# A change to a kernel

A Trainium2 kernel in raw Bass. Each change is traced through the code before it is run; then its result is given, and at the end why.

## The inputs

The reference program's inputs, by name, type and shape:

~~~text
x: float32 [16, 512, 640]
ctx_2048: float32 [16, 512, 1024]
L0_xattn_to_q_w: float32 [640, 640]
L0_xattn_to_k_w: float32 [1024, 640]
L0_xattn_to_v_w: float32 [1024, 640]
L0_xattn_to_k_object_w: float32 [1024, 640]
L0_xattn_to_v_object_w: float32 [1024, 640]
L0_xattn_to_k_others_w: float32 [1024, 640]
L0_xattn_to_v_others_w: float32 [1024, 640]
L0_xattn_to_k_ip_w: float32 [1024, 640]
L0_xattn_to_v_ip_w: float32 [1024, 640]
L0_xattn_to_out_w: float32 [640, 640]
L0_xattn_to_out_b: float32 [640]
~~~

## The kernel

This version passes the check below. Parts that the changes do not touch are left out, as marked.

~~~python
import math
from collections import namedtuple
from contextlib import ExitStack
import concourse.bass as bass
from concourse import mybir
ALU = mybir.AluOpType
ACT = mybir.ActivationFunctionType
AX_X = mybir.AxisListType.X
F32 = mybir.dt.float32
F32R = mybir.dt.float32r
BATCH = 16
TOK = 512
CH = 640
CTX = 1024
HD = 32
P = 128
QC = CH // P
CC = CTX // P
HPU = P // HD
N_TXT, N_OBJ, N_OTH = 77, 4, 4
SMALL = N_TXT + N_OBJ + N_OTH
# ... lines 22 to 24 left out
HI, LO = 0, 1
PASSES = ((HI, HI), (HI, LO), (LO, HI))
IPN = TOK - SMALL + 1
REST_B = BATCH // 2
REST_N = REST_B * REST
TXT_BATCHES = ((0, 5), (5, 10), (10, 13), (13, 16))
TXT_ROWS = ((0, 384), (384, 768), (768, 1024), (1024, 1232))
TXT = len(TXT_BATCHES)
V_TXT = (2, 3, 0, 1)
RUNS = TXT + BATCH
# ... lines 35 to 41 stand in the diff
A11, A12, S4, A22, S1, S2, S3 = range(OPS)
B11, B21, B22, T4, T1, T2, T3 = range(OPS)
PRODUCT_ORDER = (0, 5, 6, 4, 1, 3, 2)
# ... lines 45 to 53 left out
HR = 9
PR = 8
STEPS = 8
QT = TOK // P
KT = TOK // P
PAIRS = HPU * QT // 2
ITEMS = HPU * KT
DUOS = ITEMS // 2
ROWS_S = 3 * HD
TURN = 2 * GROUPS * HPU
ROWS_ST = ROWS_S + 2 * GROUPS
BLOCKS = ((HI, HI), (LO, HI), (HI, LO))
IP = GROUPS - 1
PARTS = ((0, HPU // 2), (HPU // 2, HPU))
PAIRS_UPTO = [2 * to for _, to in PARTS]
PRODUCTS = QC * len(PASSES)
# ... lines 70 to 73 left out
X_EARLY = 3
Y_LAG = 9
Y_SLOT = 5
# ... lines 77 to 89 stand in the diff
PeOps = namedtuple("PeOps", "queries scores rest")
ActOps = namedtuple("ActOps", "rows rest")
DveOps = namedtuple("DveOps", "set_rows keep_queries rows rest")
def attention(nc, d):
    def sem(name):
        return nc.alloc_semaphore(name)
    def at(name, shape, dt, offset):
        return nc.alloc_sbuf_tensor_at(name, shape, dt, offset=offset)
    def size(shape):
        return 4 * math.prod(shape[1:])
# ... lines 100 to 103 left out
    def above(name, shape, dt):
        nonlocal low
        low += size(shape)
        return at(name, shape, dt, low - size(shape))
    pack, values_shape = [P, HPU, TOK], [P, KT, P]
    top, low = nc.sbuf_usable_end // P * P, -(-nc.sbuf_base // P) * P
# ... lines 110 to 122 left out
    q_second, k_second = below("qpack1", pack, F32R), below("kpack1", pack, F32R)
    from_second_packs = top
    qpack = [q_first, q_second] + [below(f"qpack{r}", pack, F32R) for r in range(2, QKR)]
# ... lines 126 to 136 stand in the diff
    st_ps = nc.alloc_psum_tensor("st_ps", [P, 2, 512], F32)
    om_ps = nc.alloc_psum_tensor("om_ps", [P, 2, 512], F32)
    o_ps, m_ps = om_ps[:, 0, :], om_ps[:, 1, :]
    const_in = sem("const_in")
# ... lines 141 to 144 left out
    x_read = sem("x_read")
    rows_in, rows_set = sem("rows_in"), sem("rows_set")
    q_acc, q_hi, q_lo = sem("q_acc"), sem("q_hi"), sem("q_lo")
# ... lines 148 to 153 stand in the diff
    row_max = sem("row_max")
    sm_sub = sem("sm_sub")
    sm_exp = sem("sm_exp")
# ... lines 157 to 197 left out
    def sync_ops(sp):
# ... lines 199 to 217 left out
        def pack_queries(u):
            r = u % QKR
            if u >= QKR:
                sp.wait_ge(st_done, DUOS * (u - QKR + 1))
            sp.wait_ge(q_lo, u + 1)
            for n, (part, _) in enumerate(BLOCKS):
                sp.dma_start(qpack[r][n * HD:(n + 1) * HD, :, :].bitcast(F32), q_out[:, part, :].bitcast(F32)).then_inc(q_packed[r], 16)
# ... lines 225 to 253 left out
                sp.dma_start(output_rows(w), d["xT"][b, rows, :]).then_inc(res_last[w - LAST], 16)
        def first_values():
            load_values(0)
# ... lines 257 to 264 stand in the diff
            sp.dma_start(small_rows, d["group_rows"]).then_inc(rows_in, 16)
        def slot(w):
            if w <= TAIL and unit(w - Y_SLOT):
# ... lines 268 to 277 left out
            if w == TAIL + 1:
                load_residual(w - Y_SLOT + 2)
            if w == TAIL + 2:
# ... lines 281 to 288 stand in the diff
                load_residual(w - Y_SLOT + 1)
            if w == TAIL + 1:
                store_output(w - Y_SLOT + 1)
# ... lines 292 to 305 left out
            sp.wait_ge(y_last, 16 * QC)
        return SyncOps(load_rows, pack_keys, pack_queries, first_values, first_lse, rest)
# ... lines 308 to 314 stand in the diff
        def split_wo(c):
            pool.wait_ge(wo_in[c], 16)
            nc.gpsimd.tensor_copy(wo[:, HI, c, :], wo_raw[:, c, :]).then_inc(w_hi, 1)
            pool.wait_ge(w_hi, c + 1)
            nc.gpsimd.tensor_tensor(wo[:, LO, c, :], wo_raw[:, c, :], wo[:, HI, c, :].bitcast(F32),
                                    ALU.subtract).then_inc(w_lo, 1)
        def split_x(m, c):
            pool.wait_ge(x_in[c], 16 * (m // QC))
            nc.gpsimd.tensor_copy(xs[:, HI, c, :], x_raw[:, c, :]).then_inc(x_hi, 1)
            pool.wait_ge(x_hi, m - QC + c + 1)
            nc.gpsimd.tensor_tensor(xs[:, LO, c, :], x_raw[:, c, :], xs[:, HI, c, :].bitcast(F32),
                                    ALU.subtract).then_inc(x_lo, 1)
        def less_max(u, h):
# ... lines 328 to 330 left out
            nc.gpsimd.tensor_tensor(txt, txt, over_keys(m_txt, N_TXT), ALU.add).then_inc(sm_sub, 1)
            nc.gpsimd.tensor_tensor(two, two, over_keys(m_two, N_OBJ), ALU.add).then_inc(sm_sub, 1)
# ... lines 333 to 355 left out
    def pe_ops(pe):
        def scores(u, p):
# ... lines 358 to 363 left out
            for z in range(2):
                t = t0 + z
                last = nc.tensor.matmul(s_ps[:, n % 2, z, :], qpack[r][0:ROWS_S, j, t * P:(t + 1) * P],
                                        kpack[r][0:ROWS_S, j, :], start=True, stop=True)
            last.then_inc(s_done, 1)
        def scores_t(u, duo):
# ... lines 370 to 380 left out
            for z in range(2):
                kt, j = (2 * duo + z) // HPU, (2 * duo + z) % HPU
                last = nc.tensor.matmul(transposed(u, duo)[:, z, :], kpack[r][0:ROWS_ST, j, kt * P:(kt + 1) * P],
                                        qpack[r][0:ROWS_ST, j, :], start=True, stop=True)
            last.then_inc(st_done, 1)
        def values(u, kt):
# ... lines 387 to 392 left out
            for j in range(HPU):
                last = nc.tensor.matmul(o_ps[j * HD:(j + 1) * HD, :], vt[r][:, kt, j * HD:(j + 1) * HD],
                                        probs[:, (ITEMS * u + HPU * kt + j) % PR, :], start=(kt == 0), stop=(kt == KT - 1))
            last.then_inc(pv_done, 1)
        def queries(u, products):
# ... lines 398 to 403 stand in the diff
            for n in products:
                c, (pw, px) = n // len(PASSES), PASSES[n % len(PASSES)]
                if u > 0 and u % QC == 0 and n % len(PASSES) == 0:
                    pe.wait_ge(x_lo, u - QC + c + 1)
                last = nc.tensor.matmul(m_ps[:, :], wq[:, pw, c, cols], xs[:, px, c, :], start=(n == 0),
                                        stop=(n == PRODUCTS - 1))
                if u % QC == QC - 1 and n % len(PASSES) == len(PASSES) - 1 and c < QC - 1:
                    last.then_inc(x_read, 1)
            if products[-1] == PRODUCTS - 1:
                last.then_inc(q_acc, 1)
        def output(w, products):
            if products[0] == 0:
                if w == 0:
                    pe.wait_ge(w_lo, QC)
                if unit(w + Y_LAG - 1):
                    pe.wait_ge(q_lo, w + Y_LAG)
                elif w > 0:
                    pe.wait_ge(y_added, w)
            cols = slice(w % QC * P, (w % QC + 1) * P)
            for n in products:
# ... lines 424 to 426 left out
                last = nc.tensor.matmul(m_ps[:, :], wo[:, pw, z, cols], heads[:, (w // QC * QC + z) % HR, po, :],
                                        start=(n == 0), stop=(n == PRODUCTS - 1))
            if products[-1] == PRODUCTS - 1:
                last.then_inc(y_done, 1)
        def output_chunk(w, z):
            pe.wait_ge(o_lo, LAST + z + 1)
            if z == 0:
                if w < LAST + 2:
                    pe.wait_ge(s_exp, PAIRS * UNITS)
# ... lines 436 to 442 left out
        def output_last(w):
            pe.wait_ge(o_lo, UNITS)
            for n, (pw, po) in enumerate(PASSES):
# ... lines 446 to 451 stand in the diff
            if k in q_at:
                if unit(w + 4):
                    queries(w + 4, range(*q_at[k]))
# ... lines 455 to 461 stand in the diff
                    values(w - 1, 2)
                    values(w - 1, 3)
# ... lines 464 to 469 stand in the diff
                    scores(u, p)
                products_at(w, k, Q_BEHIND_FIRST if alone else Q_BEHIND, Y_BEHIND)
# ... lines 472 to 495 left out
        return PeOps(queries, scores, rest)
    def act_ops(act):
# ... lines 498 to 503 stand in the diff
            at = (ITEMS * u + x) % PR
            nc.scalar.activation(probs[:, at:at + 2, :], transposed(u, duo), ACT.Exp).then_inc(p_done, 1)
        def ip_sums(u, p):
            j, t0, n, r = p // 2, 2 * (p % 2), PAIRS * u + p, u % VR
            act.wait_ge(s_max, 2 * (n + 1))
            for z in range(2):
                t = t0 + z
                last = nc.scalar.activation(s_ps[:, n % 2, z, SMALL:TOK], s_ps[:, n % 2, z, SMALL:TOK], ACT.Exp,
                                            bias=negmax[:, r, IP, j, t:t + 1],
                                            accum_out=sums[:, r, IP, j, t:t + 1])
            last.then_inc(s_exp, 1)
        def small_exp(u, h):
            act.wait_ge(sm_sub, 4 * u + 2 * (h + 1))
            part = small[:, QT * PARTS[h][0]:QT * PARTS[h][1], :]
            nc.scalar.activation(part, part, ACT.Exp).then_inc(sm_exp, 1)
# ... lines 519 to 551 left out
    def dve_ops(dve):
# ... lines 553 to 580 left out
        def neg_lse(u):
            hi, lo = (neglse2[:, :, part, :, :].rearrange("p t g j -> p g j t") for part in (HI, LO))
            dve.wait_ge(ln_done, u + 1)
            nc.vector.tensor_tensor(neglse[:, :, :, :], negmax[:, u % VR, :, :, :], logs[:, :, :, :],
                                    ALU.subtract).then_inc(lse_step, 1)
            dve.wait_ge(lse_step, 3 * u + 1)
            nc.vector.tensor_copy(hi, neglse[:, :, :, :]).then_inc(lse_step, 1)
            dve.wait_ge(lse_step, 3 * u + 2)
            nc.vector.tensor_tensor(lo, neglse[:, :, :, :], hi.bitcast(F32), ALU.subtract).then_inc(lse_step, 1)
# ... lines 590 to 594 left out
        def keep_queries(u):
            dve.wait_ge(q_acc, u + 1)
            if u > 0:
                dve.wait_ge(q_packed[(u - 1) % QKR], 16 * len(BLOCKS) * use(u - 1, QKR))
            nc.vector.tensor_scalar(q_out[:, HI, :], m_ps[:, :], SCALE, None, ALU.mult).then_inc(q_hi, 1)
            dve.wait_ge(q_hi, u + 1)
# ... lines 601 to 606 stand in the diff
                dve.wait_ge(y_done, (u - HR) // QC * QC + QC)
            nc.vector.tensor_copy(heads[:, u % HR, HI, :], o_ps[:, :]).then_inc(o_hi, 1)
        def heads_lo(u):
            dve.wait_ge(o_hi, u + 1)
            nc.vector.tensor_tensor(heads[:, u % HR, LO, :], o_ps[:, :], heads[:, u % HR, HI, :].bitcast(F32),
                                    ALU.subtract).then_inc(o_lo, 1)
        def add_output(w):
            if w == 0:
                dve.wait_ge(const_in, 16)
# ... lines 616 to 623 left out
        def slot(w):
            for k in range(STEPS):
# ... lines 626 to 632 left out
                if k == 0:
                    if unit(w + 1):
                        small_sums(w + 1, 1)
                    if w > LAST + Y_SLOT:
                        add_output(w - Y_SLOT - 1)
                if k == 1 and unit(w + 2):
                    small_max(w + 2, 0)
# ... lines 640 to 645 stand in the diff
                        turn_lse(w + 1)
                    if w < LATE and unit(w - Y_SLOT):
                        add_output(w - Y_SLOT + max(w - TAIL, 0))
# ... lines 649 to 652 left out
        def first_rows(m, k):
# ... lines 654 to 661 left out
            if k in (2, 5) and unit(m - 2):
                small_max(m - 2, k // 5)
# ... lines 664 to 675 stand in the diff
    wq, wq_raw, xs, x_raw = att.wq, att.wq_raw, att.xs, att.x_raw
    v_ps, k_ps, t_ps = att.s_ps, att.st_ps, att.om_ps
    def sem(name):
        return nc.alloc_semaphore(name)
    def at(name, shape, dt, offset):
        return nc.alloc_sbuf_tensor_at(name, shape, dt, offset=offset)
    def size(*shape):
        return 4 * math.prod(shape)
    def both(name, shape, offset):
# ... lines 685 to 701 stand in the diff
    w_small = [at(f"w_small{h}", [P, CC, CH], F32, in_halves + h * size(CC, CH)) for h in range(2)]
    in_c_small = in_halves + 2 * size(CC, CH)
    c_small = at("c_small", [P, CC, 2 * N_SM], F32, in_c_small)
    s_rows = at("s_rows", [P, CH], F32, in_c_small + size(CC, 2 * N_SM))
    eye = at("eye", [P, P], F32, in_c_small + size(CC, 2 * N_SM) + size(CH))
    assert in_c_small + size(CC, 2 * N_SM) + size(CH) + size(P) <= end
# ... lines 708 to 715 stand in the diff
    a21 = at("a21_raw", [P, CC2, CH2], F32, in_parts)
# ... lines 717 to 725 stand in the diff
    c_in = [[sem(f"c_in{b}_{n}") for n in range(CC)] for b in range(2)]
    half_in = [sem(f"half_in{h}") for h in range(2)]
# ... lines 728 to 733 left out
    piece_hi, piece_lo = sem("piece_hi"), sem("piece_lo")
    a_sum, t_sum = sem("a_sum"), sem("t_sum")
    k_acc, k_hi, k_lo, k_fill = sem("k_acc"), sem("k_hi"), sem("k_lo"), sem("k_fill")
    v_acc, v_sb = sem("v_acc"), sem("v_sb")
    g_acc, g_first, g_add, g_whole = sem("g_acc"), sem("g_first"), sem("g_add"), sem("g_whole")
    s_acc, s_sb = sem("s_acc"), sem("s_sb")
    t_done, ks_hi, ks_lo = sem("t_done"), sem("ks_hi"), sem("ks_lo")
# ... lines 741 to 746 stand in the diff
        return first - first % 2, last + last % 2
    K_LOAD = list(range(TXT)) + [TXT + 2 + b for b in range(BATCH)]
    V_LOAD = {2: 2, 3: 3, 0: TXT, 1: TXT + 1}
# ... lines 750 to 756 left out
    def width(run):
        if is_txt(run):
            first, last = txt_tokens(run)
# ... lines 760 to 770 left out
    def k_cols(run):
        if not is_txt(run):
            return SM, 1, IPN - 1
        return 0, k_from(run) % 2, (TXT_BATCHES[run][1] - TXT_BATCHES[run][0]) * N_TXT
    def tiles(run):
        v0, v1 = TXT_ROWS[run]
# ... lines 777 to 782 stand in the diff
        v_all += len(tiles(run))
    def tile_pair(g):
# ... lines 785 to 801 left out
    ORDER = []
    for run in range(TXT):
        ORDER += [("k", run, m) for m in range(QC)]
        ORDER += {1: [("s", 0, 0)], 2: [("s", 1, 0)], 3: [("t", 0, 0)]}.get(run, [])
    for run in V_TXT:
        ORDER += [("v", run, t) for t in range(len(tiles(run)))]
# ... lines 808 to 814 stand in the diff
        at, n = ORDER.index(first), 0
        for i, count in enumerate(counts):
            SPLITS.setdefault(ORDER[at + i], []).extend((kind, which, n + z) for z in range(count))
            n += count
    SPLITS[ORDER[0]] = [(kind, which, n) for n in range(CC) for kind, which in (("w", "k_txt"), ("c", 0))]
# ... lines 820 to 829 left out
    for part in range(len(OP_PARTS)):
        SPLITS.setdefault(("v", 1, part), []).append(("o", 0, part))
    for g in range(TILE_PAIRS - 1):
        SUMS[("g", g, 0)] = ("o", g + 1)
        for part in range(len(OP_PARTS)):
            SPLITS.setdefault(("g", g, part), []).append(("o", g + 1, part))
    for n in range(CC):
        SPLITS.setdefault(("g", n + 4, 4), []).append(("w", "k_ip", n))
# ... lines 838 to 858 stand in the diff
        return v_ps[:, (v_base[run] + t) % 2, half, :]
    def k_place(run, m):
        if run == 0 and m >= 2:
            return (t_ps[:, 0, :], t_ps[:, 1, :], v_ps[:, 1, 0, :])[m - 2]
        return k_ps[:, (k_base(run) + m) % 2, :]
    def sync_part(sp):
        def load_c(load, n):
            run, b = LOAD_RUN[load], buffer(load)
            rows = slice(n * P, (n + 1) * P)
            if n == 0:
                if 2 <= load < TXT:
                    sp.wait_ge(k_acc, k_base(load - 1))
                elif TXT <= load < TXT + 2:
                    sp.wait_ge(v_acc, v_base[V_TXT[load - TXT + 1]])
                elif TXT + 2 <= load < TXT + 4:
                    sp.wait_ge(g_acc, OPS * (TILE_PAIRS - 1 + load - TXT - 2))
                elif load >= TXT + 4:
                    sp.wait_ge(k_acc, k_base(run - 1))
# ... lines 877 to 883 stand in the diff
                sp.dma_start(w_small[h][:, n, z * S_COLS:(z + 1) * S_COLS],
                             d[f"{part}_{g}"][n * P:(n + 1) * P, cols]).then_inc(half_in[h], 16)
# ... lines 886 to 892 left out
        def load_pair(g):
            if g >= 2:
                sp.wait_ge(piece_lo, split_upto(*(("o", g - 2, part) for part in range(len(OP_PARTS)))))
            for h, (src, first, rows) in enumerate(tile_pair(g)):
                sp.dma_start(pair[g % 2][:, h, :, :, 0:rows].rearrange("p a n t -> p (a n) t"),
                             src[:, first:first + rows].rearrange("(n p) t -> p n t", p=P)).then_inc(pair_in[g % 2], 16)
# ... lines 899 to 911 left out
        for n in range(CC):
            load_w("v_txt", n)
        for n in range(CC):
# ... lines 915 to 921 stand in the diff
        load_quarter(w_ops_raw[:, LO, A12, :, :], 1, 0)
        for n in range(CC):
# ... lines 924 to 933 left out
        for b in range(2):
            for n in range(CC):
                load_c(K_LOAD[TXT + b], n)
        load_c_small()
# ... lines 938 to 943 stand in the diff
            if b == 5:
                sp.wait_ge(s_acc, 4)
# ... lines 946 to 949 left out
        first = att.sync_ops(sp)
        for r in range(2):
# ... lines 952 to 971 stand in the diff
                act.wait_ge(wq_in[n], 16)
                nc.scalar.activation(wq[:, HI, n, :], wq_raw[:, n, :], ACT.Copy).then_inc(piece_hi, 1)
            elif kind == "x":
                act.wait_ge(x_in[n], 16)
# ... lines 976 to 982 stand in the diff
                nc.scalar.activation(c[b][:, HI, n, 0:wd], c_raw[b][:, LO, n, 0:wd], ACT.Copy).then_inc(piece_hi, 1)
            elif kind == "a":
                act.wait_ge(a_sum, 4)
                nc.scalar.activation(w_ops[:, HI, which, :, :], w_ops_raw[:, LO, which, :, :], ACT.Copy).then_inc(piece_hi, 1)
            else:
                (i0, i1), rows = OP_PARTS[n], pair_rows(which)
                if n == 0:
                    slot_free(act, which)
                    act.wait_ge(pair_in[which % 2], 32 * (which // 2 + 1))
                    raw = pair[which % 2][:, 0, :, :, 0:rows]
                elif n == 1:
                    raw = pair[which % 2][:, 1, 1:2, :, 0:rows]
                else:
                    act.wait_ge(t_sum, 4 * (which + 1))
                    raw = ops_raw[which % 2][:, LO, i0:i1, :, 0:rows]
                nc.scalar.activation(ops[which % 2][:, HI, i0:i1, :, 0:rows], raw, ACT.Copy).then_inc(piece_hi, 1)
        def keep_k(run, m):
            k0, (to, at, n) = k_base(run) + m, k_cols(run)
            act.wait_ge(k_acc, k0 + 1)
# ... lines 1002 to 1008 stand in the diff
            act.wait_ge(k_lo, k0 + 1)
            if not is_txt(run):
                act.wait_ge(k_fill, k0 - k_base(TXT) + 1)
            for part in (HI, LO):
# ... lines 1013 to 1019 left out
                nc.scalar.dma_start(dst, src.bitcast(F32)).then_inc(k_stored[k0 % KR], 16)
# ... lines 1021 to 1097 left out
        first = att.act_ops(act)
        for i, step in enumerate(ORDER):
# ... lines 1100 to 1102 left out
            if i > 0:
                store(ORDER[i - 1])
            if step in FIRST_EXP:
# ... lines 1106 to 1111 stand in the diff
            if kind == "q":
                hi, lo, raw = wq[:, HI, n, :], wq[:, LO, n, :], wq_raw[:, n, :]
# ... lines 1114 to 1120 stand in the diff
            elif kind == "a":
                hi, lo, raw = w_ops[:, HI, which, :, :], w_ops[:, LO, which, :, :], w_ops_raw[:, LO, which, :, :]
            else:
                (i0, i1), rows, r = OP_PARTS[n], pair_rows(which), which % 2
                hi, lo = ops[r][:, HI, i0:i1, :, 0:rows], ops[r][:, LO, i0:i1, :, 0:rows]
                raw = (pair[r][:, 0, :, :, 0:rows], pair[r][:, 1, 1:2, :, 0:rows], ops_raw[r][:, LO, i0:i1, :, 0:rows])[n]
            nc.vector.tensor_tensor(lo, raw, hi.bitcast(F32), ALU.subtract).then_inc(piece_lo, 1)
        def weight_sums():
# ... lines 1129 to 1131 left out
            nc.vector.tensor_tensor(s3, a11, a21[:, :, :], ALU.subtract).then_inc(a_sum, 1)
            dve.wait_ge(a_sum, 1)
            nc.vector.tensor_tensor(s2, s1, a11, ALU.subtract).then_inc(a_sum, 1)
            dve.wait_ge(a_sum, 3)
            nc.vector.tensor_tensor(s4, a12, s2, ALU.subtract).then_inc(a_sum, 1)
# ... lines 1137 to 1155 left out
        def keep_pair(g, n):
# ... lines 1157 to 1173 left out
            elif n == 5:
                dve.wait_ge(v_stored[r], 16 * len(range(r, v_all, 2)) + 32 * len(range(r, g, 2)))
                nc.vector.tensor_tensor(v_out[0:rows, r, 0, CH2:CH], pair_bank(g, A22), u2, ALU.add).then_inc(g_add, 1)
            elif n == 6:
                nc.vector.tensor_tensor(v_out[0:rows, r, 1, 0:CH2], pair_bank(g, S4), u2, ALU.add).then_inc(g_add, 1)
        def keep_t():
            dve.wait_ge(ks_hi, 2)
            nc.vector.tensor_tensor(k_small[:, LO, 0:4, :].rearrange("p m t -> p (m t)"), t_ps[:, 0, :],
                                    k_small[:, HI, 0:4, :].rearrange("p m t -> p (m t)").bitcast(F32),
                                    ALU.subtract).then_inc(ks_lo, 1)
            nc.vector.tensor_tensor(k_small[:, LO, 4, :], t_ps[:, 1, 0:P], k_small[:, HI, 4, :].bitcast(F32),
                                    ALU.subtract).then_inc(ks_lo, 1)
        first = att.dve_ops(dve)
        for step in ORDER:
            kind, a, b = step
            if step in SUMS:
                if SUMS[step][0] == "a":
                    weight_sums()
                else:
# ... lines 1193 to 1214 stand in the diff
            pool.wait_ge(k_hi, k0 + 1)
            src = k_small[:, :, m, :].rearrange("p a (g t) -> p a g t", g=2)[:, :, :, b * N_OBJ:(b + 1) * N_OBJ]
            nc.gpsimd.tensor_copy(k_out[:, k0 % KR, :, 0:SM].rearrange("p a (g t) -> p a g t", g=2), src).then_inc(k_fill, 1)
# ... lines 1218 to 1224 stand in the diff
                    first.copy_rows(2)
# ... lines 1226 to 1233 stand in the diff
                pe.wait_ge(piece_lo, split_upto(("c", 0, q)))
                for m in range(QC):
                    for z, (pw, px) in enumerate(PASSES):
                        last = nc.tensor.matmul(k_place(0, m)[:, 0:k_width(0)], w0[:, pw, q, m * P:(m + 1) * P],
                                                c[0][:, px, q, 0:k_width(0)], start=(q == 0 and z == 0),
                                                stop=(q == CC - 1 and z == len(PASSES) - 1))
                    if q == CC - 1:
                        last.then_inc(k_acc, 1)
        first = att.pe_ops(pe)
        def first_scores(n):
            if n == 0:
                pe.wait_ge(g_add, 5 * TILE_PAIRS)
                pe.wait_ge(g_whole, TILE_PAIRS)
            first.scores(n // PAIRS, n % PAIRS)
        def k_block(run, m):
            k0, n, name, b = k_base(run) + m, k_width(run), "k_txt" if is_txt(run) else "k_ip", buffer(K_LOAD[run])
# ... lines 1250 to 1253 left out
                pe.wait_ge(g_whole, TILE_PAIRS - 1)
            pe.wait_ge(k_lo, k0 - 1 if k0 >= QC + 2 else 2)
            for q in range(CC):
# ... lines 1257 to 1263 stand in the diff
                    last.then_inc(k_acc, 1)
                if (run, m, q) in FIRST_S:
                    first_scores(FIRST_S[(run, m, q)])
        def v_tile(run, t):
            v0, (a, rows), b = v_base[run] + t, tiles(run)[t], buffer(V_LOAD[run])
            if t == 0:
                pe.wait_ge(piece_lo, split_upto(("c", V_LOAD[run], CC - 1), ("w", "v_txt", CC - 1)))
            if v0 == 1:
                pe.wait_ge(k_lo, QC)
            elif v0 >= 2:
                pe.wait_ge(v_sb, v0 - 1)
            for half in range(2):
                for q in range(CC):
                    for z, (px, pw) in enumerate(PASSES):
                        last = nc.tensor.matmul(v_place(run, t, half)[0:rows, 0:CH2], c[b][:, px, q, a:a + rows],
# ... lines 1279 to 1281 left out
        def product(g, n):
# ... lines 1283 to 1304 left out
            for q in range(CC2):
                for z, (px, pw) in enumerate(PASSES):
                    last = nc.tensor.matmul(pair_bank(g, i), ops[r][:, px, i, q, 0:rows], w_ops[:, pw, i, q, :],
# ... lines 1308 to 1310 left out
        def small(n):
# ... lines 1312 to 1315 left out
            else:
                pe.wait_ge(ks_lo, 2)
            pe.wait_ge(half_in[h], 32 * CC * (n // 2 + 1))
            for q in range(CC):
                for g in range(2):
                    last = nc.tensor.matmul(t_ps[g * N_SM:(g + 1) * N_SM, h, 0:S_COLS],
# ... lines 1322 to 1324 left out
            last.then_inc(s_acc, 1)
        def small_transposes():
            pe.wait_ge(eye_in, 16)
            pe.wait_ge(s_sb, 2)
            for m in range(QC):
                last = nc.tensor.transpose(t_ps[:, m // 4, m % 4 * P:(m % 4 + 1) * P], s_rows[:, m * P:(m + 1) * P], eye[:, :])
            last.then_inc(t_done, 1)
        for kind, a, b in ORDER:
            if kind == "k" and a == 0:
# ... lines 1334 to 1347 stand in the diff
            elif kind == "g":
                product(a, b)
            elif kind == "s":
                small(a)
# ... lines 1352 to 1358 stand in the diff
    with ExitStack() as ctx:
        block = ctx.enter_context(nc.Block())
# ... lines 1361 to 1386 left out
def kernel(**inputs):
# ... lines 1388 to 1391 left out
    x, context = _np.asarray(inputs["x"]), _np.asarray(inputs["ctx_2048"])
    host = {"xT": x.transpose(0, 2, 1), "ctxT": context.transpose(0, 2, 1)}
    by_channel = context.transpose(2, 0, 1)
    at = 0
# ... lines 1396 to 1403 left out
    rows = _np.zeros((2 * GROUPS, TOK), _np.float32)
# ... lines 1405 to 1413 left out
    d["kT"] = nc.dram_tensor("kT", (BATCH, 2, CH, TOK), F32, kind="Internal").ap()
# ... lines 1415 to 1421 left out
~~~

## The check

Each version is built for the chip and then run in the instruction-level simulator with its race detector on. The run must end, and the outputs must be finite and agree with the reference within bounds. A version can fail by a data race, a semaphore race, a deadlock, NaN or inf, wrong values, a read of memory that it has not written, or a refusal by the build. The simulator fills memory that was never written with NaN and refuses most reads of bytes that still belong to an earlier tile.

## Change 1, to the kernel above

~~~diff
--- before.py
+++ after.py
@@ -35,7 +35,8 @@
 S_COLS = CH // 2
 N_SM = BATCH * N_OBJ
 SM = N_OBJ + N_OTH
-KR = 5
+KR = 4
+DEFER = 3
 K_COLS = SM + IPN
 CH2, CC2 = CH // 2, CC // 2
 OPS = 7
@@ -77,13 +78,16 @@
 Y_AHEAD = {1: (0, 4), 2: (5, 10), 3: (10, 13)}
 Y_BEHIND = {1: (4, 5), 3: (13, 15)}
 FIRST = 4
+LATE_KEYS = {0: {1: (0, 8), 2: (8, 16), 3: (16, 24)}, 1: {0: (0, 6), 1: (6, 12), 2: (12, 18), 3: (18, 24)},
+             2: {0: (0, 6), 1: (6, 12), 2: (12, 18), 3: (18, 24)}}
 LAST = UNITS - QC
 LATE = UNITS - 2
 TAIL = UNITS - FIRST
 Y_LATE = {0: [(LAST, 0)], 1: [(LAST, 1)], 2: [(LAST + 1, 0)], 3: [(LAST + 1, 1)], 4: [(UNITS - 1, 0), (UNITS - 1, 1)], 5: [(LAST, 2)], 6: [(LAST + 1, 2)], 7: [(UNITS - 1, 2)]}
 Y_LAST = {3: [(LAST, 3)], 5: [(LAST + 1, 3)], 7: [(UNITS - 1, 3)]}
 Attention = namedtuple("Attention", "sync_ops pool_ops pe_ops act_ops dve_ops wq wq_raw xs x_raw s_ps st_ps om_ps "
-                                    "from_second_packs from_values")
+                                    "from_second_packs from_values from_late_weights from_late_context small_stored")
+LateKeys = namedtuple("LateKeys", "weights context staging k_stored k_fill")
 Projections = namedtuple("Projections", "sync scalar vector gpsimd tensor")
 SyncOps = namedtuple("SyncOps", "load_rows pack_keys pack_queries first_values first_lse rest")
 PoolOps = namedtuple("PoolOps", "copy_rows less_max rest")
@@ -126,11 +130,13 @@
     k_early = [k_first, k_second] + [below(f"kpack{r}", pack, F32R) for r in range(2, QKR - 1)]
     vt = [below(f"vt{r}", values_shape, F32) for r in range(VR)]
     from_values = top
+    probs = above("probs", [P, PR, TOK], F32)
     kpack = k_early + [above(f"kpack{QKR - 1}", pack, F32R)]
+    from_late_weights = low + size([P, FIRST - 1, 2, TOK])
+    heads = above("heads", [P, HR, 2, TOK], F32R)
+    from_late_context = low
     wo_raw = at("wo_raw", [P, QC, CH], F32, low + QC * CH * 4)
     wo = above("wo", [P, 2, QC, CH], F32R)
-    probs = above("probs", [P, PR, TOK], F32)
-    heads = above("heads", [P, HR, 2, TOK], F32R)
     out = above("out", [P, OR, TOK], F32)
     bias = above("bias", [P, QC], F32)
     s_ps = nc.alloc_psum_tensor("s_ps", [P, 2, 2, 512], F32)
@@ -148,6 +154,8 @@
     q_packed = [sem(f"q_packed{r}") for r in range(QKR)]
     k_packed = [sem(f"k_packed{r}") for r in range(QKR)]
     v_in = [sem(f"v_in{r}") for r in range(VR)]
+    late_acc, late_hi, late_lo = sem("late_acc"), sem("late_hi"), sem("late_lo")
+    late_stored, small_stored = sem("late_stored"), sem("small_stored")
     s_done = sem("s_done")
     s_max = sem("s_max")
     s_exp = sem("s_exp")
@@ -257,8 +265,16 @@
             load_values(1)
         def first_lse():
             pack_lse(0)
+        def store_late(j):
+            m = QC - DEFER + j
+            sp.wait_ge(late_lo, j + 1)
+            for part in (HI, LO):
+                sp.dma_start(d["kT"][BATCH - 1, part, m * P:(m + 1) * P, SMALL:TOK],
+                             d["late"].staging[:, part, :].bitcast(F32)).then_inc(late_stored, 16)
+        def load_bias():
+            sp.wait_ge(late_stored, 32 * DEFER)
+            sp.dma_start(bias[:, :], d["bias"]).then_inc(const_in, 16)
         def load_wo():
-            sp.dma_start(bias[:, :], d["bias"]).then_inc(const_in, 16)
             for c in range(QC):
                 sp.dma_start(wo_raw[:, c, :], d["wo"][c * P:(c + 1) * P, :]).then_inc(wo_in[c], 16)
         def load_rows():
@@ -281,8 +297,12 @@
                 store_output(LAST - 1)
             if unit(w + 1):
                 pack_lse(w + 1)
-            if w == 2:
+            if w < DEFER:
+                store_late(w)
+            if w == DEFER - 1:
                 load_wo()
+            if w == DEFER:
+                load_bias()
             if w <= TAIL and unit(w - Y_SLOT):
                 store_output(w - Y_SLOT)
             if w == TAIL:
@@ -308,7 +328,7 @@
     def pool_ops(pool):
         def copy_rows(r):
             pool.wait_ge(rows_set, r)
-            pool.wait_ge(sm_sub, 4 if r < FIRST - 1 else 4 * (FIRST - 2))
+            pool.wait_ge(sm_sub, 4 * (FIRST - 2))
             nc.gpsimd.tensor_copy(kpack[r][ROWS_S:ROWS_ST, :, :],
                                   kpack[0][ROWS_S:ROWS_ST, :, :].bitcast(F32)).then_inc(rows_set, 1)
             pool.wait_ge(rows_set, r + 1)
@@ -398,6 +418,8 @@
             if products[0] == 0:
                 if unit(u - Y_LAG):
                     pe.wait_ge(y_added, u - Y_LAG + 1)
+                elif FIRST <= u < FIRST + DEFER:
+                    pe.wait_ge(late_lo, u - FIRST + 1)
                 elif u > 0:
                     pe.wait_ge(q_lo, u)
             cols = slice(u % QC * P, (u % QC + 1) * P)
@@ -446,6 +468,16 @@
                 last = nc.tensor.matmul(product_bank(w), wo[:, pw, QC - 1, (w - LAST) * P:(w - LAST + 1) * P],
                                         heads[:, (UNITS - 1) % HR, po, :], start=False, stop=(n == len(PASSES) - 1))
             last.then_inc(y_done, 1)
+        def late_keys(j, products):
+            m, keys = QC - DEFER + j, d["late"]
+            if products[0] == 0:
+                pe.wait_ge(q_lo, FIRST + j)
+            for n in products:
+                q, (pw, px) = n // len(PASSES), PASSES[n % len(PASSES)]
+                last = nc.tensor.matmul(m_ps[:, 0:IPN], keys.weights[:, m, pw, q, :], keys.context[:, px, q, :],
+                                        start=(n == 0), stop=(n == CC * len(PASSES) - 1))
+            if products[-1] == CC * len(PASSES) - 1:
+                last.then_inc(late_acc, 1)
         def products_at(w, k, q_at, y_at):
             if k in y_at and unit(w - Y_SLOT):
                 output(w - Y_SLOT + max(w - TAIL, 0), range(*y_at[k]))
@@ -455,7 +487,7 @@
                 else:
                     output(w - Y_SLOT + 1 + w - TAIL, range(*q_at[k]))
         def slot(w):
-            alone = w < Y_SLOT and (w + 4) % QC > 0
+            alone = DEFER <= w < Y_SLOT
             for k in range(STEPS):
                 scores_t(w, k)
                 if k == 0 and w > 0:
@@ -464,6 +496,8 @@
                 if k == 4:
                     values(w, 0)
                     values(w, 1)
+                if w < DEFER and k in LATE_KEYS[w]:
+                    late_keys(w, range(*LATE_KEYS[w][k]))
                 products_at(w, k, Q_AHEAD_FIRST if alone else Q_AHEAD, Y_AHEAD)
                 u, p = pair_at(w, k + 1)
                 if unit(u):
@@ -498,6 +532,12 @@
         def prob(u, duo):
             x = 2 * duo
             act.wait_ge(st_done, DUOS * u + duo + 1)
+            if (u, duo) == (0, 0):
+                act.wait_ge(small_stored, 32 * DEFER)
+                act.wait_ge(d["late"].k_fill, QC * BATCH - DEFER)
+            if (u, duo) == (0, 1):
+                for r in range(KR):
+                    act.wait_ge(d["late"].k_stored[r], 32 * len(range(r, QC * RUNS - DEFER, KR)))
             kt_done = KT * u + (x + 1 - PR) // HPU + 1
             if kt_done > 0:
                 act.wait_ge(pv_done, kt_done)
@@ -601,6 +641,15 @@
             nc.vector.scalar_tensor_tensor(out=q_out[:, LO, :], in0=m_ps[:, :], scalar=SCALE,
                                            in1=q_out[:, HI, :].bitcast(F32), op0=ALU.mult,
                                            op1=ALU.subtract).then_inc(q_lo, 1)
+        def keep_late(j):
+            staging = d["late"].staging
+            dve.wait_ge(late_acc, j + 1)
+            if j > 0:
+                dve.wait_ge(late_stored, 32 * j)
+            nc.vector.tensor_copy(staging[:, HI, :], m_ps[:, 1:IPN]).then_inc(late_hi, 1)
+            dve.wait_ge(late_hi, j + 1)
+            nc.vector.tensor_tensor(staging[:, LO, :], m_ps[:, 1:IPN], staging[:, HI, :].bitcast(F32),
+                                    ALU.subtract).then_inc(late_lo, 1)
         def heads_hi(u):
             dve.wait_ge(pv_done, KT * (u + 1))
             if u >= HR:
@@ -640,6 +689,8 @@
                 if k == 2 and unit(w - 1):
                     heads_hi(w - 1)
                     heads_lo(w - 1)
+                if k == 4 and w < DEFER:
+                    keep_late(w)
                 if k == 4:
                     if unit(w + 1):
                         neg_lse(w + 1)
@@ -664,12 +715,11 @@
             if k == 4 and unit(m - 2):
                 small_sums(m - 2, 0)
         def rest():
-            keep_queries(FIRST - 1)
             for w in range(UNITS + Y_SLOT + 1):
                 slot(w)
         return DveOps(set_rows, keep_queries, first_rows, rest)
     return Attention(sync_ops, pool_ops, pe_ops, act_ops, dve_ops, wq, wq_raw, xs, x_raw, s_ps, st_ps, om_ps,
-                     from_second_packs, from_values)
+                     from_second_packs, from_values, from_late_weights, from_late_context, small_stored)
 def project_context(nc, d):
     d["kT_txt"] = nc.dram_tensor("kT_txt", (2, CH, BATCH * N_TXT), F32, kind="Internal").ap()
     att = d["attention"] = attention(nc, d)
@@ -685,17 +735,22 @@
         return at(name, shape, F32R, offset), at(f"{name}_raw", shape, F32, offset)
     base, end = -(-nc.sbuf_base // P) * P, nc.sbuf_usable_end // P * P
     w_size, c_size, ops_size = size(2, CC, CH), size(2, CC, IPN), size(2, OPS, CC2, P)
-    in_w2 = base
-    in_c0 = in_w2 + w_size
-    in_k_out = in_c0 + c_size
-    in_k_small = in_k_out + -(-size(KR, 2, K_COLS) // P) * P
-    in_c1 = in_k_small + size(2, QC, 2 * N_SM)
+    pair_size, k_small_size = size(2, 2, CC2, P), size(2, QC, 2 * N_SM)
+    in_k_small = base
+    in_k_out = base + -(-k_small_size // (8 * P)) * 8 * P
+    in_w2 = att.from_late_weights - size(QC - DEFER, 2, CC, P)
+    in_c0 = att.from_late_context
+    in_c1 = in_c0 + ops_size
     in_top = in_c1 + c_size
-    assert in_top <= att.from_second_packs and in_c1 <= att.from_values
+    in_late = in_c0 + c_size
+    assert in_k_out + size(KR, 2, K_COLS) <= in_w2 and in_w2 + w_size <= in_c0
+    assert in_top <= att.from_second_packs and in_c1 <= att.from_values and in_late + size(2, IPN - 1) <= att.from_values
     w2, w2_raw = both("w_split2", [P, 2, CC, CH], in_w2)
+    w_ip, w_ip_raw = both("w_split_ip", [P, QC, 2, CC, P], in_w2)
     c0, c0_raw = both("ctx_split0", [P, 2, CC, IPN], in_c0)
     c1, c1_raw = both("ctx_split1", [P, 2, CC, IPN], in_c1)
     k_out = at("k_out", [P, KR, 2, K_COLS], F32R, in_k_out)
+    k_late = at("k_late", [P, 2, IPN - 1], F32R, in_late)
     k_small = at("k_small", [P, 2, QC, 2 * N_SM], F32R, in_k_small)
     w0, w0_raw = both("w_split0", [P, 2, CC, CH], in_top)
     in_halves = in_top + w_size
@@ -708,8 +763,7 @@
     ops0, ops0_raw = both("tok_ops0", [P, 2, OPS, CC2, P], in_c0)
     ops1, ops1_raw = both("tok_ops1", [P, 2, OPS, CC2, P], in_c1)
     ops, ops_raw = (ops0, ops1), (ops0_raw, ops1_raw)
-    pair_size = size(2, 2, CC2, P)
-    in_pair0, in_pair1 = in_c0 + ops_size, in_c1 + ops_size
+    in_pair0, in_pair1 = in_k_out, in_c1 + ops_size
     pair = [at("tok_pair0", [P, 2, 2, CC2, P], F32, in_pair0), at("tok_pair1", [P, 2, 2, CC2, P], F32, in_pair1)]
     in_parts = in_pair0 + pair_size
     x_part, u2_part, u3_part = (at(name, [P, CH2], F32, in_parts + i * size(CH2)) for i, name in enumerate(("x_part", "u2_part", "u3_part")))
@@ -717,9 +771,9 @@
     v_out = at("v_out", [P, 2, 2, CH], F32, in_pair1 + pair_size)
     in_w_ops = end - size(2, OPS, CC2, CH2)
     w_ops, w_ops_raw = both("w_ops", [P, 2, OPS, CC2, CH2], in_w_ops)
-    assert in_parts + max(3 * size(CH2), size(CC2, CH2)) <= in_k_small
+    assert in_parts + max(3 * size(CH2), size(CC2, CH2)) <= in_w2
     assert in_pair1 + pair_size + size(2, 2, CH) <= in_w_ops
-    w, w_raw = {"k_txt": w0, "v_txt": w2, "k_ip": w2}, {"k_txt": w0_raw, "v_txt": w2_raw, "k_ip": w2_raw}
+    w, w_raw = {"k_txt": w0, "v_txt": w2}, {"k_txt": w0_raw, "v_txt": w2_raw}
     c, c_raw = (c0, c1), (c0_raw, c1_raw)
     w0_in, w2_in = ([sem(f"w{i}_in{n}") for n in range(CC)] for i in (0, 2))
     w_in, w_landed = {"k_txt": w0_in, "v_txt": w2_in, "k_ip": w2_in}, {"k_txt": 16, "v_txt": 16, "k_ip": 32}
@@ -741,6 +795,7 @@
     k_stored = [sem(f"k_stored{r}") for r in range(KR)]
     v_stored = [sem(f"v_stored{r}") for r in range(2)]
     sv_stored = sem("sv_stored")
+    d["late"] = LateKeys(w_ip, c0, k_late, k_stored, k_fill)
     def txt_tokens(run):
         (b0, b1), (v0, v1) = TXT_BATCHES[run], TXT_ROWS[run]
         first, last = min(b0 * N_TXT, v0), max(b1 * N_TXT, v1)
@@ -777,6 +832,11 @@
         return [(a + v0 - txt_tokens(run)[0], n) for a, n in v_tiles(v1 - v0)]
     def k_base(run):
         return run * QC
+    K_ALL = k_base(RUNS) - DEFER
+    def k_slots(run):
+        return range(QC if run < RUNS - 1 else QC - DEFER)
+    def stored_upto(r, blocks):
+        return 32 * len(range(r, blocks, KR))
     v_base, v_all = {}, 0
     for run in V_TXT:
         v_base[run] = v_all
@@ -808,7 +868,7 @@
     for g in range(TILE_PAIRS):
         ORDER += [("g", g, n) for n in range(OPS)]
     for run in range(TXT, RUNS):
-        ORDER += [("k", run, m) for m in range(QC)]
+        ORDER += [("k", run, m) for m in k_slots(run)]
         ORDER += {TXT + 1: [("s", 2, 0)], TXT + 2: [("s", 3, 0)]}.get(run, [])
     SPLITS, SUMS = {}, {}
     def spread(kind, which, first, counts):
@@ -838,21 +898,27 @@
     spread("c", K_LOAD[TXT], ("g", TILE_PAIRS - 1, 3), (2, 2, 2, 2))
     for run in range(TXT + 1, RUNS):
         spread("c", K_LOAD[run], ("k", run - 1, 1), (2, 2, 2, 2))
+    def sooner(back, m):
+        i = m - back * QC - DEFER
+        return RUNS + i // QC, i % QC
     for n in range(QC):
-        SPLITS.setdefault(("k", RUNS - 3, n), []).extend((("q", 0, n), ("x", 0, n)))
+        SPLITS.setdefault(("k", *sooner(3, n)), []).extend((("q", 0, n), ("x", 0, n)))
     NUMBER = {piece: n for n, piece in enumerate(piece for step in ORDER for piece in SPLITS.get(step, ()))}
     def split_upto(*pieces):
         return 1 + max(NUMBER[piece] for piece in pieces)
-    FIRST_S = {at: n for n, at in enumerate(
-        [(RUNS - 2, *x) for x in ((2, 1), (2, 4), (2, 7), (3, 2), (3, 5), (4, 0), (4, 3), (4, 6))]
-        + [(RUNS - 1, *x) for x in ((1, 3), (1, 5), (1, 7), (2, 2), (2, 5), (2, 7), (3, 3), (3, 7), (4, 3), (4, 7))])}
-    FIRST_EXP = {("k", RUNS - 2, 1): (0, 2), ("k", RUNS - 2, 2): (2, 4), ("k", RUNS - 2, 3): (4, 7), ("k", RUNS - 2, 4): (7, 8),
-                 ("k", RUNS - 1, 0): (8, 10), ("k", RUNS - 1, 1): (10, 13), ("k", RUNS - 1, 2): (13, 15),
-                 ("k", RUNS - 1, 3): (15, 17), ("k", RUNS - 1, 4): (17, 18)}
-    FIRST_MAX = {("k", RUNS - 2, 1): (0, 3), ("k", RUNS - 2, 2): (3, 5), ("k", RUNS - 2, 3): (5, 8),
-                 ("k", RUNS - 1, 0): (8, 11), ("k", RUNS - 1, 1): (11, 14),
-                 ("k", RUNS - 1, 2): (14, 16), ("k", RUNS - 1, 3): (16, 18)}
-    FIRST_LESS = {(RUNS - 2, 3): (0, 0), (RUNS - 2, 4): (0, 1), (RUNS - 1, 1): (1, 0), (RUNS - 1, 2): (1, 1)}
+    FIRST_S = {(*sooner(back, m), q): n for n, (back, m, q) in enumerate(
+        [(2, *x) for x in ((2, 1), (2, 4), (2, 7), (3, 2), (3, 5), (4, 0), (4, 3), (4, 6))]
+        + [(1, *x) for x in ((1, 3), (1, 5), (1, 7), (2, 2), (2, 5), (2, 7), (3, 3), (3, 7))])}
+    FIRST_EXP = {("k", *sooner(2, 1)): (0, 2), ("k", *sooner(2, 2)): (2, 4), ("k", *sooner(2, 3)): (4, 7), ("k", *sooner(2, 4)): (7, 8),
+                 ("k", *sooner(1, 0)): (8, 10), ("k", *sooner(1, 1)): (10, 13), ("k", *sooner(1, 2)): (13, 15),
+                 ("k", *sooner(1, 3)): (15, 16)}
+    FIRST_MAX = {("k", *sooner(2, 1)): (0, 3), ("k", *sooner(2, 2)): (3, 5), ("k", *sooner(2, 3)): (5, 8),
+                 ("k", *sooner(1, 0)): (8, 11), ("k", *sooner(1, 1)): (11, 14),
+                 ("k", *sooner(1, 2)): (14, 16)}
+    FIRST_LESS = {sooner(2, 3): (0, 0), sooner(2, 4): (0, 1), sooner(1, 1): (1, 0), sooner(1, 2): (1, 1)}
+    FIRST_Q = {sooner(2, 0): 0, sooner(2, 2): 1, sooner(1, 1): 2}
+    FIRST_KEPT = {("k", *sooner(2, 0)): 0, ("k", *sooner(2, 2)): 1, ("k", *sooner(1, 0)): 2}
+    FIRST_LAST = range(PAIRS * 2, PAIRS * 2 + 2)
     def first_step(n):
         return (n + PAIRS + STEPS - 2) // STEPS, (n + PAIRS + STEPS - 2) % STEPS
     def v_place(run, t, half):
@@ -877,7 +943,19 @@
             src = d["ctxT_txt"][rows, slice(*txt_tokens(run))] if is_txt(run) else d["ctxT"][run - TXT, rows, TOK - IPN:TOK]
             sp.dma_start(c_raw[b][:, LO, n, 0:width(run)], src).then_inc(c_in[b][n], 16)
         def load_w(name, n):
-            sp.dma_start(w_raw[name][:, LO, n, :], d[name][n * P:(n + 1) * P, :]).then_inc(w_in[name][n], 16)
+            rows = d[name][n * P:(n + 1) * P, :]
+            if name == "k_ip":
+                sp.dma_start(w_ip_raw[:, :, LO, n, :], rows.rearrange("p (m c) -> p m c", c=P)).then_inc(w_in[name][n], 16)
+            else:
+                sp.dma_start(w_raw[name][:, LO, n, :], rows).then_inc(w_in[name][n], 16)
+        def store_late_small():
+            sp.wait_ge(ks_lo, 2)
+            cols = slice((BATCH - 1) * N_OBJ, BATCH * N_OBJ)
+            for m in range(QC - DEFER, QC):
+                for part in (HI, LO):
+                    sp.dma_start(d["kT"][BATCH - 1, part, m * P:(m + 1) * P, N_TXT:SMALL].rearrange("p (g t) -> p g t", g=2),
+                                 k_small[:, part, m, :].rearrange("p (g t) -> p g t", g=2)[:, :, cols].bitcast(F32))\
+                        .then_inc(att.small_stored, 16)
         def load_halves(part, h, n):
             cols = slice(h * S_COLS, (h + 1) * S_COLS)
             for z, g in enumerate(("obj", "oth")):
@@ -915,7 +993,7 @@
             load_c(3, n)
         sp.wait_ge(t_done, 1)
         for r in range(KR):
-            sp.wait_ge(k_stored[r], 32 * TXT)
+            sp.wait_ge(k_stored[r], stored_upto(r, k_base(TXT)))
         load_quarter(w_ops_raw[:, LO, A11, :, :], 0, 0)
         load_quarter(a21[:, :, :], 0, 1)
         load_quarter(w_ops_raw[:, LO, A22, :, :], 1, 1)
@@ -938,6 +1016,7 @@
         for h in range(2):
             for n in range(CC):
                 load_halves("v", h, n)
+        store_late_small()
         for b in range(2, BATCH - 1):
             for n in range(CC):
                 load_c(K_LOAD[TXT + b], n)
@@ -952,20 +1031,20 @@
             sp.wait_ge(v_stored[r], 16 * len(range(r, v_all, 2)) + 32 * len(range(r, TILE_PAIRS, 2)))
         first.load_rows()
         for r in range(KR):
-            sp.wait_ge(k_stored[r], 32 * (TXT + 1))
+            sp.wait_ge(k_stored[r], stored_upto(r, k_base(TXT + 1)))
         first.pack_keys(0)
         first.pack_keys(1)
+        first.pack_queries(0)
+        first.pack_queries(1)
         for n in range(CC):
             load_c(K_LOAD[RUNS - 1], n)
-        first.pack_queries(0)
-        first.pack_queries(1)
         sp.wait_ge(k_acc, k_base(RUNS - 1))
-        first.first_values()
         first.pack_keys(2)
         first.pack_queries(2)
+        first.first_values()
         first.first_lse()
         for r in range(KR):
-            sp.wait_ge(k_stored[r], 32 * RUNS)
+            sp.wait_ge(k_stored[r], stored_upto(r, K_ALL))
     def scalar_part(act):
         def split_hi(kind, which, n):
             if kind == "q":
@@ -976,7 +1055,10 @@
                 nc.scalar.activation(xs[:, HI, n, :], x_raw[:, n, :], ACT.Copy).then_inc(piece_hi, 1)
             elif kind == "w":
                 act.wait_ge(w_in[which][n], w_landed[which])
-                nc.scalar.activation(w[which][:, HI, n, :], w_raw[which][:, LO, n, :], ACT.Copy).then_inc(piece_hi, 1)
+                if which == "k_ip":
+                    nc.scalar.activation(w_ip[:, :, HI, n, :], w_ip_raw[:, :, LO, n, :], ACT.Copy).then_inc(piece_hi, 1)
+                else:
+                    nc.scalar.activation(w[which][:, HI, n, :], w_raw[which][:, LO, n, :], ACT.Copy).then_inc(piece_hi, 1)
             elif kind == "c":
                 b, wd = buffer(which), width(LOAD_RUN[which])
                 act.wait_ge(c_in[b][n], landed(which))
@@ -1002,7 +1084,7 @@
             if run == TXT and m == 0:
                 act.wait_ge(g_add, 5 * TILE_PAIRS)
             if k0 >= KR:
-                act.wait_ge(k_stored[k0 % KR], 32 * (k0 // KR))
+                act.wait_ge(k_stored[k0 % KR], stored_upto(k0 % KR, k0))
             nc.scalar.activation(k_out[:, k0 % KR, HI, to:to + n], k_place(run, m)[:, at:at + n], ACT.Copy).then_inc(k_hi, 1)
         def store_k(run, m):
             k0, rows = k_base(run) + m, slice(m * P, (m + 1) * P)
@@ -1106,6 +1188,8 @@
                 for n in range(*FIRST_EXP[step]):
                     first.rows(*first_step(n))
         store(ORDER[-1])
+        for n in FIRST_LAST:
+            first.rows(*first_step(n))
     def vector_part(dve):
         def split_lo(kind, which, n):
             dve.wait_ge(piece_hi, NUMBER[(kind, which, n)] + 1)
@@ -1114,7 +1198,10 @@
             elif kind == "x":
                 hi, lo, raw = xs[:, HI, n, :], xs[:, LO, n, :], x_raw[:, n, :]
             elif kind == "w":
-                hi, lo, raw = w[which][:, HI, n, :], w[which][:, LO, n, :], w_raw[which][:, LO, n, :]
+                if which == "k_ip":
+                    hi, lo, raw = w_ip[:, :, HI, n, :], w_ip[:, :, LO, n, :], w_ip_raw[:, :, LO, n, :]
+                else:
+                    hi, lo, raw = w[which][:, HI, n, :], w[which][:, LO, n, :], w_raw[which][:, LO, n, :]
             elif kind == "c":
                 b, wd = buffer(which), width(LOAD_RUN[which])
                 hi, lo, raw = c[b][:, HI, n, 0:wd], c[b][:, LO, n, 0:wd], c_raw[b][:, LO, n, 0:wd]
@@ -1193,22 +1280,24 @@
                     token_sums(SUMS[step][1])
             for piece in SPLITS.get(step, ()):
                 split_lo(*piece)
-            if step == ("k", RUNS - 2, 0):
+            if FIRST_KEPT.get(step) == 0:
                 first.set_rows()
-                first.keep_queries(0)
-            if step == ("k", RUNS - 2, 2):
-                first.keep_queries(1)
+            if FIRST_KEPT.get(step, 2) < 2:
+                first.keep_queries(FIRST_KEPT[step])
             if kind == "k":
                 keep_k(a, b)
             elif kind == "t":
                 keep_t()
             elif kind == "g":
                 keep_pair(a, b)
-            if step == ("k", RUNS - 1, 0):
+            if FIRST_KEPT.get(step) == 2:
                 first.keep_queries(2)
             if step in FIRST_MAX:
                 for n in range(*FIRST_MAX[step]):
                     first.rows(*first_step(n))
+        first.keep_queries(FIRST - 1)
+        for n in FIRST_LAST:
+            first.rows(*first_step(n))
     def gpsimd_part(pool):
         def fill_small(run, m):
             k0, b = k_base(run) + m, run - TXT
@@ -1218,7 +1307,7 @@
         pool.wait_ge(ks_lo, 2)
         first = att.pool_ops(pool)
         for run in range(TXT, RUNS):
-            for m in range(QC):
+            for m in k_slots(run):
                 if (run, m) == (RUNS - 1, 0):
                     pool.wait_ge(k_acc, k_base(RUNS - 1))
                     first.copy_rows(1)
@@ -1226,8 +1315,10 @@
                 fill_small(run, m)
                 if (run, m) in FIRST_LESS:
                     first.less_max(*FIRST_LESS[(run, m)])
-        pool.wait_ge(k_acc, k_base(RUNS))
-        pool.wait_ge(k_fill, k_base(RUNS) - k_base(TXT))
+        pool.wait_ge(k_acc, K_ALL)
+        pool.wait_ge(k_fill, K_ALL - k_base(TXT))
+        for r in range(KR):
+            pool.wait_ge(k_stored[r], stored_upto(r, K_ALL))
     def tensor_part(pe):
         def k_first():
             for q in range(CC):
@@ -1257,7 +1348,8 @@
                 if m == 0:
                     pe.wait_ge(piece_lo, split_upto(("c", K_LOAD[run], q)))
                 for z, (pw, px) in enumerate(PASSES):
-                    last = nc.tensor.matmul(k_place(run, m)[:, 0:n], w[name][:, pw, q, m * P:(m + 1) * P],
+                    weights = w_ip[:, m, pw, q, :] if name == "k_ip" else w[name][:, pw, q, m * P:(m + 1) * P]
+                    last = nc.tensor.matmul(k_place(run, m)[:, 0:n], weights,
                                             c[b][:, px, q, a:a + n], start=(q == 0 and z == 0),
                                             stop=(q == CC - 1 and z == len(PASSES) - 1))
                 if q == CC - 1:
@@ -1334,14 +1426,11 @@
                 if b == 0:
                     k_first()
             elif kind == "k":
-                if (a, b) == (RUNS - 2, 0):
+                if FIRST_Q.get((a, b)) == 0:
                     pe.wait_ge(piece_lo, split_upto(("q", 0, QC - 1), ("x", 0, QC - 1)))
                     pe.wait_ge(s_sb, 4)
-                    first.queries(0, range(PRODUCTS))
-                if (a, b) == (RUNS - 2, 2):
-                    first.queries(1, range(PRODUCTS))
-                if (a, b) == (RUNS - 1, 1):
-                    first.queries(2, range(PRODUCTS))
+                if (a, b) in FIRST_Q:
+                    first.queries(FIRST_Q[a, b], range(PRODUCTS))
                 k_block(a, b)
             elif kind == "v":
                 v_tile(a, b)
@@ -1352,7 +1441,9 @@
             else:
                 small_transposes()
         first.queries(FIRST - 1, range(PRODUCTS))
-        pe.wait_ge(k_lo, k_base(RUNS))
+        for n in FIRST_LAST:
+            first_scores(n)
+        pe.wait_ge(k_lo, K_ALL)
     d["projections"] = Projections(sync_part, scalar_part, vector_part, gpsimd_part, tensor_part)
 def attend(nc, d):
     projections, att = d["projections"], d["attention"]
~~~

### Trace

Step 1, the hunks in order.
- KR goes 5 to 4, and DEFER=3 is new.
- `LATE_KEYS` and the `LateKeys` tuple are new.
- `probs` and `heads` move around `kpack[3]`, and `from_late_weights` and `from_late_context` mark places there.
- The `late_*` and `small_stored` semaphores are new.
- SP gains `store_late` and `load_bias`, and `load_wo` is ordered behind the third store.
- `copy_rows` always waits for sm_sub 8.
- `queries` waits for late_lo for u=4..6. PE gains `late_keys` in m_ps, ACT `prob` gains waits, and DVE gains `keep_late`.
- The projection layout is rebuilt, with `w_ip`, `k_late` and `pair0` at `in_k_out`.
- K blocks stop at K_ALL=97, and `sooner` moves the first-attention work three steps earlier.
- Pairs 16 and 17 come after the loop, and so does `keep_queries(3)`.

Step 2, layout in bytes. The lines that place the first buffers are partly left out, so offsets are relative and take low = base before `probs`. probs is 0..16384, kpack[3] 16384..24576, heads 24576..61440 (9 x 4096), wo 61440..87040. k_small is 2*5*128*4 = 5120. k_out is 5120 + 4*2*436*4 = 19072. in_w2 = 24576+12288-16384 = 20480, and w_size 40960 ends at 61440, equal to in_c0. The assert `in_w2 + w_size <= in_c0` holds exactly. c0 ends at 88832, k_late at 92248, c1 spans 90112..117504. pair0 is 5120..13312, and the parts end at 13312+5120 = 18432, under 20480. w_small, c_small, s_rows and eye end at 206592, lower than the old layout by 896. pair1 and v_out end at 137216, also 896 lower than before. The new bound `in_late + size(2, IPN - 1) <= att.from_values` needs 92248; `out` starts at 87040 and must itself end below the same top, so three slots of it would suffice. OR is left out.

Step 3, are the late weights intact? m=2..4 take 24576 bytes from heads slot 3 to the end of heads. Slot w writes heads[w-1], so heads slot 3 is first written in slot 4. By then DVE has passed `dve.wait_ge(late_acc, j + 1)` with j=2. The m=0,1 part lies over the end of kpack[3] and heads 0..2. SP packs unit 3 only after `stored_upto(r, K_ALL)`, and pool reaches its rest after `pool.wait_ge(k_acc, K_ALL)`. Those orders hold.

Step 4, is the late context really c0? `buffer` is left out. Load 6 waits for `g_acc` 7*(TILE_PAIRS-1), which frees the ops buffer of pair TILE_PAIRS-2. With 427 remaining tokens times 8 batches over 128 there are 27 pairs, so pair 25 frees ops1: load 6 uses buffer 1, and load 21 by alternation buffer 0. Load 20 is then c1, which fits `first_values` waiting only for k_acc 95. c0 matches.

Step 5, who overwrites c0? wo_raw starts at 61440+12800, inside c0. SP slot 2 runs `store_late(2)`, waiting for late_lo 3, before `load_wo()`. late_lo 3 follows late_acc 3, hence every late matmul. `out` and `bias` follow `load_bias`, which waits for late_stored 96 in slot 3; the residual for output 0 is loaded at w=5. Thus k_late is also drained.

Step 6, k_small and k_out under probs. prob(0,0) writes bytes 0..4096 after `small_stored` 96 (3 blocks, 2 parts, 16 each) and k_fill 5*16-3 = 77. prob(0,1) writes 4096..8192 after all k_stored counts for 97 blocks: r=0 has 25 blocks, the others 24. Later probs sit behind these on ACT. The tail of k_out at 16384..19072 lies in kpack[3]; SP and pool both wait for the stores. Ring use: block 96 uses slot 0, and its wait is 32*24, equal to the prior uses.

Step 7, the m_ps chain. late_keys(0) waits q_lo 4, which `keep_queries(3)` reaches before DVE's rest. queries(4) waits late_lo 1; late_keys(1) waits q_lo 5; queries(5) waits late_lo 2; late_keys(2) waits q_lo 6; queries(6) waits late_lo 3; queries(7) waits q_lo 7. Products are 0..24 in each slot = CC*3. Could late_keys(1) at step 0 of slot 1 wait for a keep that stands behind a later score? Q_AHEAD and the DVE step of `keep_queries` are left out. The old `output` waits for the same value, q_lo w+4, at step 1, one step later, so the printed lines leave a small risk and show no cycle.

Step 8, staging. keep_late(1) waits late_stored 32; SP issues store_late(0) in slot 0 after `pack_lse(1)`, whose values come from neg_lse(1) in DVE slot 0, after keep_late(0). No circle. Columns 1..427 of 428 make 427, equal to SMALL..511. The small columns 77..84 of batch 15 are stored from k_small as [P,2,4], after ks_lo 2. HI and LO land in both destinations, so columns 77..511 of kT are fully written for m=2..4.

Step 9, the shifted starts. sooner(2,0) = (17,2), sooner(1,0) = (18,2), sooner(1,1) = (18,3), sooner(1,3) = (19,0). x and q pieces go to (16,2)..(17,1), ahead of queries(0) at (17,2). keep_queries(2) runs after keep_k(18,2), and PE issues queries(2) before k_block(18,3), needing only q_lo 2. DVE rows 14 and 15 at (18,4) need scores issued inside (19,0). That block needs k_lo 94 and the pieces of load 21, both produced before those rows, as splits stand first in each step. Load 21 waits for k_acc 90 and, behind pack_queries(1), q_lo 2 from (17,4). This resolves.

Step 10, copy_rows at (19,0) needs sm_sub 8. FIRST_LESS stands at (18,0), (18,1), (18,3), (18,4), two increments each, so 8 are in. kpack[2] lies over c1; `pool.wait_ge(k_acc, 95)` closes run 18's reads.

Step 11, the tail. PE runs queries(3), then pairs 16 and 17. DVE's keep_queries(3) needs q_packed[2], and SP issues pack_queries(2) before `first_values`. DVE and ACT both take rows 16 and 17 afterwards, so no step is skipped or doubled.

Step 12, w_ip over w2. One k_ip chunk now touches every m, hence pieces spread over the v_txt area. The wait before its loads is left out; every v tile reads all chunks, so even the old per-chunk load had to follow the last v tile. Shapes are [P,5,128] on both sides. pair0 now lies on k_out's start; the k_stored wait for blocks 0..19 precedes the quarter loads, and `g_add` guards block 20's first write.

Step 13, weighing. No fault was found in the printed lines. The riskiest access is the load of wo over c0, closed by `sp.wait_ge(late_lo, j + 1)` ahead of load_wo. What remains is hidden placement, chiefly the step where queries(4) is kept. The forecast is a pass.

Verdict before the run: it passes the check (chance of passing: 77 in 100).

### Result

The version passed the check. It also gave the right result on a Trainium2 chip.

## Why change 1 passed

A near version failed with a data race:

~~~text
RaceCondition: Single-core race (core 0)
WRITE(kpack3_71) without proper synchronization with prior op READ(k_out_85) which is DVE instruction #700, but this WRITE is only synchronized with DVE instructions through #699.
Prior Instruction I-26032 : DVE TensorTensor wait:S[k_hi]>=96 out=[dt.float32r@k_out_85_set+3060:[[3488, 128], [1, 427]]] in=[dt.float32@st_ps_set+513:[[1024, 128], [1, 427]], dt.float32@k_out_85_set+2624:[[3488, 128], [1, 427]]] op=AluOpType.subtract  update:S[k_lo]++1
Current Instruction I-3015 :  PL TensorCopy wait:S[sm_sub]>=8 out=[dt.float32r@kpack3_71_set+196608:[[2048, 8], [1, 2048]]] in=[dt.float32@kpack0_62_set+196608:[[2048, 8], [1, 2048]]]  update:S[rows_set]++1
~~~

From that version to this one:

~~~diff
--- before.py
+++ after.py
@@ -1318,4 +1318,6 @@
         pool.wait_ge(k_acc, K_ALL)
         pool.wait_ge(k_fill, K_ALL - k_base(TXT))
+        for r in range(KR):
+            pool.wait_ge(k_stored[r], stored_upto(r, K_ALL))
     def tensor_part(pe):
         def k_first():
~~~

`above("probs", ...)` followed by `kpack[QKR - 1]` puts kpack[3] at bytes 16384 to 24576 above the common base. The new `in_k_out` puts k_out at 5120 to 19072, so the last k_out slot, slot 3 (15584 to 19072), runs into kpack[3]. The Pool `copy_rows` write there needs that slot finished.

At the end of `gpsimd_part` the near version had only the waits for `k_acc` at K_ALL = 97 and for `k_fill` at K_ALL - k_base(TXT) = 77. The message names the pair. The DVE subtract reads k_out from element 2624 = 3*872 + 8, slot 3 HI, after `k_hi` >= 96: it is block 95. Its bytes, 15616 to 17324, pass 16384. `k_acc` 97 proves little, because block 96 on PE waits only for `k_lo` k0 - 1 = 95. `k_fill` follows k_hi, not k_lo.

The added loop waits for `k_stored[r]` at `stored_upto(r, K_ALL)`, which is 32*24 for r = 3. ACT issues each store behind `act.wait_ge(k_lo, k0 + 1)`, so that count proves both the DVE subtract and the DMA reads of the slot complete. The need for such a wait comes from the code and the message. The run prints only the DVE pair; a race with the store DMAs, which the same wait covers, is not run.

The trace in hindsight. Step 6 decided it: "The tail of k_out at 16384..19072 lies in kpack[3]; SP and pool both wait for the stores." That is the pair the near version raced on. It did not show why `k_acc` and `k_fill` fall short. Step 13 ranked the wo load over c0 as riskiest; the near version failed at step 6's place. The pass settles, for the simulator, the placement left open in step 2, the cycle in step 7 and the unseen wait in step 12. Steps 4 and 10 rested on the left-out `buffer`, the token count and the place of kpack[2]; step 7 on Q_AHEAD.

To carry over. When a layout change lets a staging ring overlap a later buffer, compute which ring slot overlaps, and check that each engine writing the later buffer waits for that slot's last reader; a count of the producing matmuls or fills does not prove it.
